# A change to a kernel

A Trainium2 kernel in raw Bass. Each change is traced through the code before it is run; then its result is given, and at the end why.

## The inputs

From the reference program:

~~~python
kernel_name = 'mk_gps_d1_gnn_r8_4cd7d1'
~~~

The reference program's inputs, by name, type and shape:

~~~text
x: float32 [6250, 256]
src: int32 [206250]
dst: int32 [206250]
L0_gnn_W: float32 [256, 256]
L0_gnn_a_l: float32 [1, 4, 64]
L0_gnn_a_r: float32 [1, 4, 64]
L0_mix_t: float32 [4]
L0_mix_w_qkv: float32 [256, 384]
L0_mix_mem_kv: float32 [2, 4, 32, 4]
L0_mix_w_out: float32 [128, 256]
L0_mix_b_out: float32 [256]
L0_mix_g_out: float32 [256]
L0_mix_g_pre: float32 [256]
L0_ffn_Wr: float32 [256, 8]
L0_ffn_br: float32 [8]
L0_ffn_ln_g: float32 [8, 256]
L0_ffn_ln_b: float32 [8, 256]
L0_ffn_W1: float32 [8, 256, 1024]
L0_ffn_b1: float32 [8, 1024]
L0_ffn_W2: float32 [8, 1024, 256]
L0_ffn_b2: float32 [8, 256]
~~~

## The kernel

This version passes the check below. Parts that the changes do not touch are left out, as marked.

~~~python
import concourse.bass as bass
from concourse import mybir
# ... lines 3 to 8 stand in the diff
AX = mybir.AxisListType.X
class Chain:
    def __init__(self, engine, sem):
        self.engine, self.sem, self.base, self.k, self.closed = engine, sem, 0, 0, True
    def turn(self, i, per):
        if self.closed:
            self.start, self.closed = self.base, False
        self.at, self.k, self.per = i * per + self.start, 0, per
        return self
    def straight(self):
        self.start = self.at = self.base
        self.k, self.per, self.closed = 0, None, False
        return self
    def link(self, instruction):
        self.k += 1
        instruction.then_inc(self.sem, 1)
        self.engine.wait_ge(self.sem, self.at + self.k)
    def tick(self, instruction):
        self.k += 1
        instruction.then_inc(self.sem, 1)
        return self.at + self.k
    def need(self, value):
        self.engine.wait_ge(self.sem, value)
    def publish(self, instruction, sem, count):
        instruction.then_inc(sem, 1)
        self.engine.wait_ge(sem, count)
    def done(self, turns):
        assert self.per in (None, self.k), (self.k, self.per)
        self.base, self.closed = self.start + turns * self.k, True
def first_then_rest(engine, turns, body):
    body(0)
    with engine.Fori(1, turns) as i:
        body(i)
def gps_layer_kernel(nc, x, src, dst, gnn_w, gnn_al, gnn_ar, mix_wqkv, mix_mem, mix_wout, mix_bout,
                     mix_gout, mix_gpre, wr, br, ln_g, ln_b, w1, b1, w2, b2, out):
    P = 128
    N, D = x.shape
    E = src.shape[0]
    NT = (N + P - 1) // P
    LAST = N - (NT - 1) * P
    HEADS, HD = gnn_al.shape[1], gnn_al.shape[2]
    HP = HD + 1
    KC = D // P
    EP = 125
    EC = E // EP
    assert EP * EC == E
    GT = 4
    G = GT * P
    UN = 6
    NG = (E + NT * (G - 1)) // G
    TURNS = (NG + UN - 1) // UN
    NG = TURNS * UN
    assert TURNS <= P
    NSLOT = NG * G
    COLBITS = 13
    assert NT * P <= 1 << COLBITS
    PADCOL = NT * P - 1
    PADREC = (P << COLBITS) + PADCOL
    TW = HEADS * HP + 6
    SK = 10
    STURNS = EC // SK
    assert SK * STURNS == EC
    MH, MD, MM = mix_mem.shape[1], mix_mem.shape[2], mix_mem.shape[3]
    HID = MH * MD
    QW = 3 * HID
    NE, FH = w1.shape[0], w1.shape[2]
# ... lines 75 to 79 left out
    slots = nc.dram_tensor("slots", [NSLOT, 1], I32).ap()
    table = nc.dram_tensor("table", [NT * P, TW], FP32).ap()
    top = ExitStack()
    def sem(name):
        return top.enter_context(nc.semaphore(name))
    def sb(stack, name, shape, dt=FP32):
        return stack.enter_context(nc.sbuf_tensor(name, shape, dt))
# ... lines 87 to 92 stand in the diff
        iota_row = sb(top, "iota_row", [P, P])
        iota_i = sb(top, "iota_i", [P, 1], I32)
        iota_p = sb(top, "iota_p", [P, 1])
        ones = sb(top, "ones", [P, P])
        hl = sb(top, "hl", [P, NT, HEADS])
        start_row = sb(top, "start_row", [P, NT])
        block_of = sb(top, "block_of", [1, NG], I32)
        acc = sb(top, "acc", [P, NT, HEADS * HP])
        binning_and_nodes(nc, locals())
        attention(nc, locals())
        experts(nc, locals())
def binning_and_nodes(nc, v):
    P, N, D, E, NT, LAST, HEADS, HD, HP, KC = (v[k] for k in ("P", "N", "D", "E", "NT", "LAST", "HEADS", "HD", "HP", "KC"))
# ... lines 106 to 112 stand in the diff
    with ExitStack() as s:
# ... lines 114 to 127 stand in the diff
        col_i = sb(s, "col_i", [NT, 1], I32)
        col_f = sb(s, "col_f", [NT, 1])
        start_col = sb(s, "start_col", [NT, 1])
        tri = sb(s, "tri", [P, P])
        giota = sb(s, "giota", [NT, NG])
        reached = giota
# ... lines 134 to 145 stand in the diff
                sp.dma_start(rows_i, v["src"].rearrange("(p c) -> p c", p=EP)).then_inc(sl, 16)
                sp.dma_start(cols_i, v["dst"].rearrange("(p c) -> p c", p=EP)).then_inc(sl, 16)
                sp.wait_ge(sc, 1)
                sp.dma_start(slots.rearrange("(p c) o -> p (c o)", p=P), padrec[:]).then_inc(sfill, 16)
# ... lines 150 to 159 left out
            def _(pool):
                pool.memset(padrec[:], PADREC).then_inc(sc, 1)
                pool.iota(iota_row[:], pattern=[[1, P]], base=0, channel_multiplier=0, allow_small_or_imprecise_dtypes=True).then_inc(sc, 1)
# ... lines 163 to 168 left out
            def _(dve):
                c = Chain(dve, sd)
                dve.wait_ge(sc, 7)
                dve.wait_ge(sl, 32)
                c.straight()
                c.link(dve.tensor_copy(iota_p[:], iota_i[:]))
                c.link(dve.tensor_scalar(ident[:], iota_row[:], iota_p[:], None, ALU.is_equal))
# ... lines 176 to 193 stand in the diff
                c.straight()
                c.link(dve.tensor_scalar(groups_i[:], ps_total[:, 0:NT], float(G - 1), None, ALU.add))
                c.link(dve.tensor_single_scalar(groups_i[:], groups_i[:], LG, ALU.logical_shift_right))
                c.link(dve.tensor_copy(groups_f[:], groups_i[:]))
                c.link(dve.tensor_tensor_scan(start_row[:], groups_f[:], zeros[:], 0.0, ALU.add, ALU.add))
                c.link(dve.tensor_tensor(start_row[:], start_row[:], groups_f[:], ALU.subtract))
                c.link(dve.scalar_tensor_tensor(before[:], start_row[0:EP, :], float(G), ps_before[:, 0:NT], ALU.mult, ALU.add))
                c.link(dve.tensor_scalar(col_i[:], ps_col[0:NT, 0:1], float(G - 1), None, ALU.add))
                c.link(dve.tensor_single_scalar(col_i[:], col_i[:], LG, ALU.logical_shift_right))
                c.publish(dve.tensor_copy(col_f[:], col_i[:]), sdv, 2)
                dve.wait_ge(spe, 2)
                c.link(dve.tensor_copy(start_col[:], ps_col[0:NT, 1:2]))
                c.done(1)
# ... lines 207 to 226 stand in the diff
                pe.matmul(ps_col[0:NT, 0:1], counts[:], ones[0:EP, 0:1], start=True, stop=True).then_inc(spe, 1)
                pe.wait_ge(sdv, 2)
# ... lines 229 to 234 stand in the diff
    EP, EC, G, NG, NSLOT, COLBITS, PADREC, SK, STURNS, TW = (v[k] for k in ("EP", "EC", "G", "NG", "NSLOT", "COLBITS", "PADREC", "SK", "STURNS", "TW"))
    MH, MD, MM, HID, QW, BIG, LN_EPS = (v[k] for k in ("MH", "MD", "MM", "HID", "QW", "BIG", "LN_EPS"))
    X, ident, identb, iota_row, iota_i, iota_p, ones, hl, acc = (v[k] for k in ("X", "ident", "identb", "iota_row", "iota_i", "iota_p", "ones", "hl", "acc"))
    sem, sb, pb, slots, table, records, qkv = (v[k] for k in ("sem", "sb", "pb", "slots", "table", "records", "qkv"))
    GW = HEADS * HD
    with ExitStack() as s:
        scratch = acc[:, :, :].rearrange("p a b -> p (a b)")
        used = [0]
        def carve(width):
            at = used[0]
            used[0] += width
            assert used[0] <= NT * HEADS * HP
            return scratch[:, at:at + width]
# ... lines 248 to 285 left out
        p5i = carve(1).bitcast(I32)
# ... lines 287 to 292 left out
        staged = sb(s, "staged", [EP, 2, 2, SK], I32)
        ps_t = [pb(s, f"ps_t{i}", [P, KC, P]) for i in range(2)]
        ps_g = [pb(s, f"ps_g{i}", [P, 512]) for i in range(2)]
        ps_q = [pb(s, f"ps_q{i}", [P, 512]) for i in range(2)]
        ps_c = pb(s, "ps_c", [P, 512])
        ps_m = pb(s, "ps_m", [P, 512])
# ... lines 299 to 303 left out
        S = {n: sem(n) for n in names}
        table_rows = table[:, 0:HEADS * HP].rearrange("(t p) c -> p t c", p=P)
        block = s.enter_context(nc.Block())
        @block.sync
        def _(sp):
            def turn(i, u):
                if not isinstance(i, int) or i > 0:
                    sp.wait_ge(S[f"scattered{u}"], i * 16 * SK)
                j = i * 2 + u
                sp.dma_start(staged[:, u, :, :], records[:, :, bass.ds(j * SK, SK)]).then_inc(S[f"records_staged{u}"], 16)
# ... lines 314 to 321 left out
        def _(pool):
            def turn(i, u):
                pool.wait_ge(S[f"records_staged{u}"], (i + 1) * 16)
                pool.sem_inc(S["records_taken"], 1)
                for k in range(SK):
                    pool.indirect_dma_start(slots, bass.IndirectOffsetOnAxis(staged[:, u, 0, k:k + 1], 0),
                                            staged[:, u, 1, k:k + 1], None).then_inc(S[f"scattered{u}"], 16)
# ... lines 329 to 336 left out
        def _(act):
# ... lines 338 to 396 left out
            def mix_tile(i, u):
# ... lines 398 to 403 left out
                act.activation(junk, ps_g[u][:, 0:D], ACT.Square, accum_out=n2[:, bass.ds(t, 1)]).then_inc(S["act_chain"], 1)
# ... lines 405 to 421 left out
        def _(dve):
# ... lines 423 to 449 left out
            for h in range(MH):
                ins = dve.tensor_scalar(blockm[:, h * MD:(h + 1) * MD], p5.to_broadcast([P, MD]), float(h), MD ** -0.5, ALU.is_equal, ALU.mult)
# ... lines 452 to 454 left out
            def tile(i, u):
# ... lines 456 to 468 left out
                dve.sem_inc(S["mask_made"], 1)
                c.publish(dve.copy_predicated(row_tile[:, u, :, 0:HD], nanmask.bitcast(I32).rearrange("p (h c) -> p h c", h=HEADS),
                                           ps_g[u][:, 0:GW].rearrange("p (h c) -> p h c", h=HEADS)), S["heads_kept"], t + 1)
                for n in range(2):
                    ins = dve.tensor_tensor(prod[:, n * GW:(n + 1) * GW].rearrange("p (h c) -> p h c", h=HEADS), row_tile[:, u, :, 0:HD],
# ... lines 474 to 510 left out
            parts = split.rearrange("p (t c) -> p t c", t=NT).bitcast(BF16)
# ... lines 512 to 543 left out
            with dve.Fori(0, NT) as t:
                c.turn(t, 2)
# ... lines 546 to 549 left out
            c.done(NT)
        @block.tensor
        def _(pe):
            def transposes(t, u):
                pe.wait_ge(S["normed"], t + 1)
                for k in range(KC):
                    ins = pe.transpose(ps_t[u][:, k, :], xn[:, u, k * P:(k + 1) * P], ident[:])
                ins.then_inc(S["transposed"], 1)
            def products(t, u):
# ... lines 559 to 561 left out
                for k in range(KC):
                    ins = pe.matmul(ps_q[u][:, 0:QW], xnt[:, u, k, :], w_all[:, k, GW:GW + QW], start=(k == 0), stop=(k == KC - 1))
                ins.then_inc(S["projected"], 1)
            def tile(i, u):
                t = i * 2 + u
                if not isinstance(i, int) or i > 0:
# ... lines 568 to 577 left out
            pe.transpose(ps_m[:, 0:P], kcol, ident[:]).then_inc(S["k_column_t"], 1)
# ... lines 579 to 581 left out
            pe.transpose(ps_m[0:MM, 256:256 + P], mem_e, ident[:])
            pe.transpose(ps_m[0:MM, 384:384 + P], mem_v, ident[:]).then_inc(S["mem_t"], 1)
            pe.wait_ge(S["mem_t_kept"], 1)
            pe.matmul(ps_c[:, 0:HID + 1], memkt[0:MM, :], memvt[0:MM, :], start=True, stop=False)
            def context(i, u):
                t = i * 2 + u
                pe.wait_ge(S["k_exp"], t + 1)
                pe.matmul(ps_c[:, 0:HID + 1], ktile[:, u, :], qkv[:, bass.ds(t, 1), 2 * HID:3 * HID + 1].rearrange("p a c -> p (a c)"),
                          start=False, stop=isinstance(i, int) and t == NT - 1).then_inc(S["k_used"], 1)
            with pe.Fori(0, NT // 2) as i:
# ... lines 592 to 597 left out
            pe.transpose(ps_m[:, 0:P], ctx_n, ident[:]).then_inc(S["context_t"], 1)
# ... lines 599 to 601 left out
            def mix_tile(i, u):
                t = i * 2 + u
                if not isinstance(i, int) or i > 0:
# ... lines 605 to 607 left out
                pe.transpose(ps_t[u][:, 0, :], qs[:, u, :], ident[:]).then_inc(S["q_t"], 1)
# ... lines 609 to 614 left out
            first_then_rest(pe, NT // 2, mix_pair)
            mix_tile(NT // 2, 0)
def attention(nc, v):
    P, N, D, NT, HEADS, HD, HP, G, GT, NG, UN, TURNS, COLBITS, TW, BIG, FAR = (v[k] for k in (
# ... lines 619 to 625 stand in the diff
    with ExitStack() as s:
        rank_t = sb(s, "rank_t", [TURNS, UN * G], BF16)
        columns = sb(s, "columns", [P, TURNS, TILES], I32)
        maxima = sb(s, "maxima", [P, NT, HEADS])
        left_parts = sb(s, "left_parts", [P, NT, 3, HEADS], BF16)
        pick = sb(s, "pick", [3 * HEADS, HEADS, P], BF16)
        with ExitStack() as s2:
            packed = sb(s2, "packed", [TURNS, UN * G], I32)
            packed_f = sb(s2, "packed_f", [TURNS, UN * G])
            shifted = sb(s2, "shifted", [TURNS, UN * G], I32)
            flat = sb(s2, "flat", [P, TURNS, TILES], I32)
            head_no = sb(s2, "head_no", [3 * HEADS, HEADS, P])
            part_i = sb(s2, "part_i", [P, 1], I32)
            part_f = sb(s2, "part_f", [P, 1])
            left_rest = sb(s2, "left_rest", [P, NT, HEADS])
            ps = [pb(s2, f"ps_slots{i}", [P, 512]) for i in range(UN)]
            loaded, ready, turned, chain, made = (sem(n) for n in ("slots_loaded", "packed_ready", "slots_turned", "slot_chain", "head_numbers"))
            block = s2.enter_context(nc.Block())
            @block.sync
            def _(sp):
                view = slots.rearrange("(i c) o -> i (c o)", i=TURNS)
                sp.dma_start(packed[0:MAIN, :], view[0:MAIN, :]).then_inc(loaded, 16)
                sp.dma_start(packed[MAIN:TURNS, :], view[MAIN:TURNS, :]).then_inc(loaded, 16)
# ... lines 649 to 654 left out
            def _(dve):
                c = Chain(dve, chain)
                c.straight()
                c.link(dve.tensor_single_scalar(part_i[:], iota_i[:], HEADS - 1, ALU.bitwise_and))
                c.link(dve.tensor_copy(part_f[:], part_i[:]))
                dve.wait_ge(made, 1)
                c.link(dve.tensor_scalar(pick[:], head_no[:], part_f[0:3 * HEADS, :], None, ALU.is_equal))
# ... lines 662 to 667 left out
                c.link(dve.tensor_single_scalar(shifted[:], packed[:], COLBITS, ALU.logical_shift_right))
# ... lines 669 to 673 left out
                c.link(dve.tensor_single_scalar(columns[:], flat[:], (1 << COLBITS) - 1, ALU.bitwise_and))
                c.done(1)
            @block.tensor
            def _(pe):
                pe.wait_ge(ready, 1)
                for u in range(UN):
                    for k in range(GT):
                        ins = pe.transpose(ps[u][:, k * TURNS:(k + 1) * TURNS], packed_f[:, (u * GT + k) * P:(u * GT + k + 1) * P],
                                           ident[0:TURNS, 0:TURNS])
                    ins.then_inc(turned, 1)
        with ExitStack() as s2:
            indices = sb(s2, "indices", [P, UN, GT], I32)
# ... lines 686 to 700 left out
            ps_pick = pb(s2, "ps_pick", [P, HEADS, G])
            ps_rank = pb(s2, "ps_rank", [P, G])
            ps_sum = pb(s2, "ps_sum", [P, 512])
            ps_turned = pb(s2, "ps_turned", [P, 2 * G], BF16)
# ... lines 705 to 711 stand in the diff
            block = s2.enter_context(nc.Block())
            def wait(engine, name, value):
                if not isinstance(value, int) or value > 0:
                    engine.wait_ge(S[name], value)
            def turns(engine, step, ahead):
                def turn(i):
                    for u in range(UN):
                        step(i, u)
                for u in range(-ahead, 0):
                    step(0, u)
                turn(0)
                with engine.Fori(1, TURNS - 1) as i:
                    turn(i)
                turn(TURNS - 1)
            def exists(g):
                return not isinstance(g, int) or 0 <= g < NG
            def later(i, u, n):
                return i + (u + n) // UN, (u + n) % UN
            @block.sync
# ... lines 731 to 737 stand in the diff
            def _(pool):
# ... lines 739 to 745 stand in the diff
            @block.scalar
            def _(act):
                def keep_logits(g, u):
# ... lines 749 to 751 left out
                def keep_in_row(g, u):
                    wait(act, "in_row_turned", g + 1)
                    wait(act, "summed", g - 2)
                    act.activation(in_row[:, u % 3, :, :].rearrange("p k r -> p (k r)"), ps_in_row, ACT.Copy).then_inc(S["in_row_kept"], 1)
                def row_masks(g, u):
                    wait(act, "rank_broadcast", g + 1)
                    wait(act, "largest_found", (g - 1) * HEADS)
                    act.activation(far[:, u % 2, :], ps_rank[:], ACT.Abs, bias=far_off[:], scale=FAR).then_inc(S["far_made"], 1)
                    wait(act, "far_made", g + 1)
                    wait(act, "edge_side_done", g - 1)
                    act.activation(in_row_t[:, u % 2, :], far[:, u % 2, :], ACT.Relu, bias=1.0, scale=-1.0).then_inc(S["in_row_t_made"], 1)
                act.wait_ge(S["far_off_made"], 1)
# ... lines 764 to 786 left out
            def _(dve):
# ... lines 788 to 791 left out
                dve.tensor_scalar(far_off[:], iota_p[:], -FAR, None, ALU.mult).then_inc(S["far_off_made"], 1)
                def maximum(g, u, b):
                    for h in range(HEADS):
# ... lines 795 to 801 stand in the diff
                    left = hl[:, bass.ds(b, 1), :].rearrange("p a h -> p (a h)")
                    parts = left_parts[:, bass.ds(b, 1), :, :].rearrange("p a t h -> p (a t) h")
                    so_far = maxima[:, bass.ds(b, 1), :].rearrange("p a h -> p (a h)")
                    new, side = new_max[:, u % 2, :], row_side[:, u % 2]
                    r.turn(g, 6)
                    wait(dve, "edge_side_done", g - 1)
                    dve.tensor_scalar(side[:, :, 0, :], parts, 1.0, None, ALU.mult)
                    wait(dve, "largest_found", (g + 1) * HEADS)
                    n = r.tick(dve.tensor_tensor(bound[:], largest[:], left, ALU.add))
                    yield
                    r.need(n)
                    n = r.tick(dve.scalar_tensor_tensor(bound[:], bound[:], 0.2, bound[:], ALU.mult, ALU.max))
                    yield
                    r.need(n)
                    n = r.tick(dve.tensor_tensor(new, bound[:], so_far, ALU.max))
                    yield
                    r.need(n)
                    n = r.tick(dve.tensor_copy(side[:, 0, 1, :], new))
                    yield
                    r.need(n)
# ... lines 822 to 824 left out
                    n = r.tick(dve.tensor_tensor(new, side[:, 0, 1, :], side[:, 1, 1, :], ALU.add))
                    yield
                    r.need(n)
# ... lines 828 to 831 left out
                    r.tick(dve.tensor_scalar(so_far, new, 1.0, None, ALU.mult))
                    yield
                def edge_steps(g, u):
                    heads = rows[:, u, :, 0:HEADS * HP].rearrange("p k (h c) -> p k h c", h=HEADS)
                    e.turn(g, 3)
                    wait(dve, "edge_side_done", g + 1)
                    n = e.tick(dve.tensor_reduce(edge_side[:].rearrange("p k v h -> p k (v h)"),
                                                 ps_edge.rearrange("p (k t c) -> p k c t", k=GT, t=3), AX, ALU.add))
                    yield
                    e.need(n)
                    wait(dve, "exp_made", g)
                    n = e.tick(dve.tensor_tensor(logit[:], heads[:, :, :, HD], edge_side[:, :, 0, :], ALU.add))
                    yield
                    e.need(n)
                    n = e.tick(dve.scalar_tensor_tensor(logit[:], logit[:], 0.2, logit[:], ALU.mult, ALU.max))
                    yield
                    e.need(n)
# ... lines 849 to 869 left out
                def step(i, u):
                    g = i * UN + u
                    if u == 0 and (not isinstance(g, int) or g > 0):
# ... lines 873 to 904 left out
                c.straight()
# ... lines 906 to 913 left out
            def _(pe):
                def broadcast_rank(i, u):
                    wait(pe, "far_made", i * UN + u)
                    pe.matmul(ps_rank[:], identb[0:TURNS, bass.ds(i, 1)].broadcast_to([TURNS, P]), rank_t[:, u * G:(u + 1) * G],
                              start=True, stop=True).then_inc(S["rank_broadcast"], 1)
                def turn_logits(i, u):
# ... lines 920 to 922 left out
                    wait(pe, "in_row_kept", g - 1)
                    for k in range(GT):
                        ins = pe.transpose(ps_lt[:, k * P:(k + 1) * P], rows[:, u, k, HEADS * HP:TW].bitcast(BF16), identb[:])
                    ins.then_inc(S["logits_turned"], 1)
                def turn_in_row(g, u):
                    wait(pe, "in_row_t_made", g + 1)
                    wait(pe, "in_row_kept", g)
                    wait(pe, "logits_t_kept", g + 1)
                    for k in range(GT):
                        ins = pe.transpose(ps_in_row[:, k * P:(k + 1) * P], in_row_t[:, u % 2, k * P:(k + 1) * P], identb[:])
                    ins.then_inc(S["in_row_turned"], 1)
# ... lines 934 to 938 left out
                def row_to_edge(g, u):
                    wait(pe, "row_side_made", g + 1)
                    wait(pe, "in_row_t_made", g + 1)
                    wait(pe, "logit_made", g)
                    for k in range(GT):
                        ins = pe.matmul(ps_edge[:, k * 6 * HEADS:(k + 1) * 6 * HEADS], in_row_t[:, u % 2, k * P:(k + 1) * P],
                                        row_side[:, u % 2].rearrange("p t v h -> p (t v h)"),
                                        start=True, stop=True)
                    ins.then_inc(S["edge_side_done"], 1)
                def sum_rows(g, u):
                    wait(pe, "messages_made", g + 1)
                    wait(pe, "in_row_kept", g + 1)
                    wait(pe, "last_messages_made", (g + 1) * HEADS * (GT - VT))
                    wait(pe, "acc_added", g)
                    for k in range(GT):
                        ins = pe.matmul(ps_sum[:, 0:HEADS * HP], in_row[:, u % 3, k, :], rows[:, u, k, 0:HEADS * HP],
                                        start=(k == 0), stop=(k == GT - 1))
                    ins.then_inc(S["summed"], 1)
# ... lines 957 to 967 left out
                    if exists(g):
                        sum_rows(g, u)
                turns(pe, step, 3)
# ... lines 971 to 977 stand in the diff
    EG = (2 * NT * P + NE * (SG - 1)) // SG
    EG += EG % 2
    in_slots = nc.dram_tensor("in_slots", [EG * SG, D], FP32).ap()
    out_slots = nc.dram_tensor("out_slots", [EG * SG, D], FP32).ap()
    with ExitStack() as s:
# ... lines 983 to 985 left out
        expert_of = sb(s, "expert_of", [1, EG], I32)
# ... lines 987 to 989 left out
        with ExitStack() as s2:
# ... lines 991 to 1000 left out
            count, before, start, groups_f = (sb(s2, n, [P, NE]) for n in ("f_count", "f_before", "f_start", "f_groups"))
            zero8 = sb(s2, "zero8", [P, NE])
            groups_i = sb(s2, "f_groups_i", [P, NE], I32)
# ... lines 1004 to 1009 left out
            ps_u = [pb(s2, f"ps_u{i}", [P, 512]) for i in range(2)]
            ps_l = [pb(s2, f"ps_l{i}", [P, 512]) for i in range(2)]
            ps_w = pb(s2, "ps_w", [P, 512])
            ps_s = pb(s2, "ps_s", [P, 512])
            names = ("f_loaded", "zeroed", "slots_cleared", "f_chain", "f_moments", "f_sigma", "u_made", "u_turned", "ut_kept", "logits_done",
                     "logits_kept", "logits_shifted", "prob_made", "counted", "count_summed", "weights_turned", "r_made", "router_misc")
            S = {n: sem(n) for n in names}
# ... lines 1017 to 1019 left out
            def _(sp):
# ... lines 1021 to 1029 left out
                assert rows % P == 0
# ... lines 1031 to 1063 left out
            def _(dve):
# ... lines 1065 to 1100 left out
                c.done(NT)
                dve.wait_ge(S["logits_kept"], NT)
                c.straight()
# ... lines 1104 to 1111 left out
                def choose(values, chosen, top):
                    c.link(dve.tensor_reduce(top, values, AX, ALU.max))
                    c.link(dve.tensor_tensor(chosen, values, each(top), ALU.is_equal))
                    c.link(dve.tensor_tensor(chosen, chosen, orders, ALU.mult))
                    c.link(dve.tensor_reduce(red[:], chosen, AX, ALU.max))
                    c.link(dve.tensor_tensor(chosen, each(red[:]), orders, ALU.is_equal))
# ... lines 1118 to 1124 left out
                c.publish(dve.tensor_reduce(count[:], rest[:].rearrange("p t e -> p e t"), AX, ALU.add), S["counted"], 1)
                dve.wait_ge(S["count_summed"], 1)
                c.link(dve.tensor_scalar(groups_i[:], ps_s[:, 16:16 + NE], float(SG - 1), None, ALU.add))
                c.link(dve.tensor_single_scalar(groups_i[:], groups_i[:], SG.bit_length() - 1, ALU.logical_shift_right))
# ... lines 1129 to 1131 left out
                c.link(dve.scalar_tensor_tensor(before[:], start[:], float(SG), ps_s[:, 0:NE], ALU.mult, ALU.add))
                for e in range(NE):
                    ins = dve.tensor_tensor_scan(pos[:, :, e], rest[:, :, e], rest[:, :, e], before[:, e:e + 1], ALU.add, ALU.max)
                c.link(ins)
# ... lines 1136 to 1145 left out
                c.done(1)
            @block.tensor
            def _(pe):
                pe.wait_ge(S["f_loaded"], 96)
                for n in range(2):
                    pe.transpose(ps_w[:, n * NE * KC:(n + 1) * NE * KC], gb_rows[:, n, :], ident[0:NE * KC, 0:NE * KC])
                pe.transpose(ps_w[:, 128:128 + NE * FC], b1_rows[:], ident[0:NE * FC, 0:NE * FC]).then_inc(S["weights_turned"], 1)
                def tile(i, u):
                    t = i * 2 + u
                    pe.wait_ge(S["u_made"], t + 1)
                    if not isinstance(i, int) or i > 0:
                        pe.wait_ge(S["logits_kept"], t - 1)
                    for k in range(KC):
                        ins = pe.transpose(ps_u[u][:, k * P:(k + 1) * P], u_tile[:, u, k * P:(k + 1) * P], ident[:])
                    ins.then_inc(S["u_turned"], 1)
# ... lines 1161 to 1169 left out
                pe.wait_ge(S["counted"], 1)
                pe.matmul(ps_s[:, 0:NE], tri[:], count[:], start=True, stop=True)
                pe.matmul(ps_s[:, 16:16 + NE], ones[:], count[:], start=True, stop=True).then_inc(S["count_summed"], 1)
        with ExitStack() as s2:
# ... lines 1174 to 1180 stand in the diff
                def tile(i, u):
                    t = i * 2 + u
                    tt = bass.ds(t, 1)
                    if not isinstance(i, int) or i > 0:
                        dve.wait_ge(S["d_ready"], t - 1)
                    dve.tensor_scalar(u_tile[:, u, :], X[:, tt, :].rearrange("p a c -> p (a c)"), mean1[:, tt], rstd1[:, tt],
                                      ALU.subtract, ALU.mult).then_inc(S["d_normed"], 1)
                    if not isinstance(i, int) or i > 0:
                        dve.wait_ge(S[f"dispatched{u}"], i * 32)
                    dve.tensor_scalar(slot_tile[:, u, :], slot_of[:, tt, :].rearrange("p a c -> p (a c)"), 1.0, None, ALU.mult)
                    dve.wait_ge(S["d_normed"], t + 1)
                    dve.tensor_scalar(v_tile[:, u, :], u_tile[:, u, :], mean2[:, tt], rstd2[:, tt], ALU.subtract, ALU.mult).then_inc(S["d_ready"], 1)
                def pair(i):
                    tile(i, 0)
                    tile(i, 1)
                first_then_rest(dve, NT // 2, pair)
                tile(NT // 2, 0)
            @block.gpsimd
# ... lines 1199 to 1205 stand in the diff
                with pool.Fori(0, NT // 2) as i:
                    tile(i, 0)
                    tile(i, 1)
                tile(NT // 2, 0)
                pool.wait_ge(S["dispatched0"], 32 * ((NT + 1) // 2))
                pool.wait_ge(S["dispatched1"], 32 * (NT // 2))
        with ExitStack() as s2:
# ... lines 1213 to 1215 left out
            xt = sb(s2, "xt", [P, 2, KC, SG])
            hid = sb(s2, "hid", [P, 2, FC, SG])
            slot_out = sb(s2, "slot_out", [P, 2, ST, D])
# ... lines 1219 to 1225 stand in the diff
                def turn(i):
                    step(i, 0)
                    step(i, 1)
                turn(0)
                with engine.Fori(1, EG // 2 - 1) as i:
                    turn(i)
                turn(EG // 2 - 1)
            def wait(engine, name, value):
                if not isinstance(value, int) or value > 0:
# ... lines 1235 to 1238 left out
            w2_view = w2.rearrange("e (k p) c -> p e k c", p=P)
            @block.sync
            def _(sp):
                def step(i, u):
# ... lines 1243 to 1255 stand in the diff
            def _(act):
                def step(i, u):
                    g = i * 2 + u
                    e = act.value_load(expert_of[0:1, bass.ds(g, 1)], min_val=0, max_val=NE - 1)
                    wait(act, "x_turned", g + 1)
                    wait(act, "hidden_done", (g - 1) * FC)
                    for k in range(KC):
                        ins = act.activation(xt[:, u, k, :], ps_x[u][:, k, :], ACT.Identity, bias=gains[:, 1, bass.ds(e * KC + k, 1)],
                                             scale=gains[:, 0, bass.ds(e * KC + k, 1)])
                    ins.then_inc(S["xt_made"], 1)
                    wait(act, "out_done", g - 1)
                    for f in range(FC):
                        wait(act, "hidden_done", g * FC + f + 1)
# ... lines 1269 to 1288 left out
            def _(pe):
                def turn_slots(i, u):
                    wait(pe, f"slots_in{u}", i * 16 + 16)
                    wait(pe, "xt_made", i * 2 + u - 1)
                    for k in range(KC):
                        for j in range(ST):
                            ins = pe.transpose(ps_x[u][:, k, j * P:(j + 1) * P], slot_in[:, u, j, k * P:(k + 1) * P], ident[:])
                    ins.then_inc(S["x_turned"], 1)
                turn_slots(0, 0)
                def step(i, u):
# ... lines 1299 to 1301 left out
                    wait(pe, "xt_made", g + 1)
                    for f in range(FC):
                        wait(pe, "gelu_done", g * FC + f - 1)
                        for k in range(KC):
                            ins = pe.matmul(ps_h[f % 2][:, 0:SG], w1_sb[:, u, k, f * P:(f + 1) * P], xt[:, u, k, :], start=(k == 0), stop=(k == KC - 1))
                        ins.then_inc(S["hidden_done"], 1)
                    if not isinstance(g, int) or g + 1 < EG:
# ... lines 1309 to 1312 left out
                    for j in range(ST):
                        for f in range(FC):
                            pe.matmul(ps_y[u][:, j, :], hid[:, u, f, j * P:(j + 1) * P], w2_sb[:, u, f, :], start=(f == 0), stop=False)
                        ins = pe.matmul(ps_y[u][:, j, :], ones[0:1, :], b2row[0:1, bass.ds(e * D, D)], start=False, stop=True)
                    ins.then_inc(S["out_done"], 1)
                turns(pe, step)
        with ExitStack() as s2:
            CB = 4
# ... lines 1321 to 1327 stand in the diff
                if not isinstance(value, int) or value > 0:
                    engine.wait_ge(S[name], value)
            def turns(engine, step):
                def turn(i):
                    for u in range(CB):
                        step(i, u)
                first_then_rest(engine, TURNS, turn)
                for u in range(NT - TURNS * CB):
                    step(TURNS, u)
            @block.scalar
            def _(act):
                def step(i, u):
                    wait(act, f"c_in{u}", i * 32)
                    act.activation(slot_tile[:, u, :], slot_of[:, bass.ds(i * CB + u, 1), :].rearrange("p a c -> p (a c)"), ACT.Copy).then_inc(S[f"c_staged{u}"], 1)
                turns(act, step)
            @block.gpsimd
            def _(pool):
# ... lines 1345 to 1351 stand in the diff
            @block.vector
            def _(dve):
                def step(i, u):
                    t = i * CB + u
                    xt_ = X[:, bass.ds(t, 1), :].rearrange("p a c -> p (a c)")
                    wait(dve, f"c_in{u}", i * 32 + 32)
                    dve.scalar_tensor_tensor(xt_, y[:, u, 0, :], weight[:, bass.ds(t, 1), 0], xt_, ALU.mult, ALU.add).then_inc(S["c_chain"], 1)
                    dve.wait_ge(S["c_chain"], t + 1)
                    dve.scalar_tensor_tensor(xt_, y[:, u, 1, :], weight[:, bass.ds(t, 1), 1], xt_, ALU.mult, ALU.add).then_inc(S["combined"], 1)
                turns(dve, step)
            @block.sync
            def _(sp):
                n = 0
                for t0 in range(0, NT - 1, 8):
                    m = min(8, NT - 1 - t0)
                    sp.wait_ge(S["combined"], t0 + m)
                    sp.dma_start(out[t0 * P:(t0 + m) * P, :].rearrange("(t p) f -> p t f", p=P), X[:, t0:t0 + m, :]).then_inc(S["stored"], 16)
                    n += 16
                sp.wait_ge(S["combined"], NT)
                sp.dma_start(out[(NT - 1) * P:N, :], X[0:LAST, NT - 1, :]).then_inc(S["stored"], 16)
                sp.wait_ge(S["stored"], n + 16)
# ... lines 1373 to 1393 left out
~~~

## The check

Each version is built for the chip and then run in the instruction-level simulator with its race detector on. The run must end, and the outputs must be finite and agree with the reference within bounds. A version can fail by a data race, a semaphore race, a deadlock, NaN or inf, wrong values, a read of memory that it has not written, or a refusal by the build. The simulator fills memory that was never written with NaN and refuses most reads of bytes that still belong to an earlier tile. The race detector takes semaphore waits and drains, with what follows from them, as order. Queue order serves between TensorE's matmuls and transposes, except in the row-tile case below; on another engine it does not order a compute instruction's write after an earlier compute instruction's read, whatever the distance. It also counts as data races, when nothing orders them, two engines on one PSUM bank and 32-partition quadrant, reads included; two matmuls from different row tiles of one tiling mode into one bank and quadrant; and two Pool instructions in which different Q7 cores both read or both write the same 16 partitions, the cores being counted from each operand's start partition. A wait on an engine's compute instruction covers its earlier compute instructions. Most reads of SBUF or PSUM bytes last written under another tensor's name are refused, padding included.

## Change 1, to the kernel above

~~~diff
--- before.py
+++ after.py
@@ -3,6 +3,7 @@
 from contextlib import ExitStack
 FP32 = mybir.dt.float32
 BF16 = mybir.dt.bfloat16
+FP16 = mybir.dt.float16
 I32 = mybir.dt.int32
 ALU = mybir.AluOpType
 ACT = mybir.ActivationFunctionType
@@ -87,6 +88,7 @@
     def pb(stack, name, shape, dt=FP32):
         return stack.enter_context(nc.psum_tensor(name, shape, dt))
     with top:
+        waits_passed = sem("waits_passed")
         X = sb(top, "X", [P, NT, D])
         ident = sb(top, "ident", [P, P])
         identb = sb(top, "identb", [P, P], BF16)
@@ -106,7 +108,7 @@
     EP, EC, G, NG, NSLOT, COLBITS, PADREC, SK, STURNS, TW = (v[k] for k in ("EP", "EC", "G", "NG", "NSLOT", "COLBITS", "PADREC", "SK", "STURNS", "TW"))
     MH, MD, MM, HID, QW, BIG, LN_EPS = (v[k] for k in ("MH", "MD", "MM", "HID", "QW", "BIG", "LN_EPS"))
     X, ident, identb, iota_row, iota_i, iota_p, ones, hl, start_row, block_of, acc = (v[k] for k in ("X", "ident", "identb", "iota_row", "iota_i", "iota_p", "ones", "hl", "start_row", "block_of", "acc"))
-    sem, sb, pb, slots, table = v["sem"], v["sb"], v["pb"], v["slots"], v["table"]
+    sem, sb, pb, slots, table, waits_passed = v["sem"], v["sb"], v["pb"], v["slots"], v["table"], v["waits_passed"]
     x = v["x"]
     LG = G.bit_length() - 1
     PAIR = MM
@@ -114,14 +116,21 @@
         records = sb(s, "records", [EP, 2, EC], I32)
         qkv = sb(s, "qkv", [P, NT, QW + 1])
         lists = acc[0:EP, :, :].rearrange("p a b -> p (a b)")
-        def edge_list(n, dt=FP32):
-            view = lists[:, n * EC:(n + 1) * EC]
-            return view if dt == FP32 else view.bitcast(dt)
+        def edge_list(n, dt):
+            view = lists[:, n * EC:(n + 1) * EC].bitcast(dt)
+            return view if dt == I32 else view.rearrange("p (u e) -> p u e", u=2)
         rows_i, cols_i, bins_i = (edge_list(n, I32) for n in range(3))
-        bin_f, mask, scan, rank = (edge_list(n) for n in range(3, 7))
-        part = edge_list(0)
+        masks, parts, scan_and_bin = (edge_list(n, FP16) for n in range(3, 6))
+        his = edge_list(0, FP16)
+        scan, bin_h = scan_and_bin[:, 0, :], scan_and_bin[:, 1, :]
+        assert EC <= 2048 and NT < P
+        HALF = 512
+        assert NSLOT // HALF <= 2048
         counts = sb(s, "counts", [EP, NT])
         before = sb(s, "before", [EP, NT])
+        before_i, half_i = (sb(s, n, [EP, NT], I32) for n in ("before_i", "half_i"))
+        before_hi, before_lo = (sb(s, n, [EP, NT]) for n in ("before_hi", "before_lo"))
+        ident_h, ident_half = (sb(s, n, [EP, EP], FP16) for n in ("ident_h", "ident_half"))
         groups_i = sb(s, "groups_i", [P, NT], I32)
         groups_f = sb(s, "groups_f", [P, NT])
         zeros = sb(s, "zeros", [P, NT])
@@ -134,12 +143,14 @@
         padrec = sb(s, "padrec", [P, NSLOT // P], I32)
         block_f = sb(s, "block_f", [1, NG])
         sl, sc, sd, spe, sdv, sfill = (sem(n) for n in ("edges_loaded", "constants_made", "list_chain", "counts_summed", "counts_ready", "slots_filled"))
+        parts_made, parts_added, bases_made, bases_added = (sem(n) for n in ("parts_made", "parts_added", "bases_made", "bases_added"))
         x_loaded = sem("x_loaded")
         with ExitStack() as s2:
             ps_before = pb(s2, "ps_before", [EP, 512])
             ps_total = pb(s2, "ps_total", [P, 512])
             ps_col = pb(s2, "ps_col", [P, 512])
             ps_block = pb(s2, "ps_block", [P, 512])
+            ps_slot = pb(s2, "ps_slot", [EP, 2048])
             block = s2.enter_context(nc.Block())
             @block.sync
             def _(sp):
@@ -176,18 +187,32 @@
                 c.link(dve.tensor_copy(identb[:], ident[:]))
                 c.link(dve.tensor_scalar(tri[:], iota_row[:], iota_p[:], None, ALU.is_gt))
                 c.link(dve.tensor_single_scalar(bins_i, rows_i, 7, ALU.logical_shift_right))
-                c.link(dve.tensor_copy(bin_f, bins_i))
+                c.link(dve.tensor_copy(bin_h, bins_i))
+                c.link(dve.tensor_copy(ident_h[:], ident[0:EP, 0:EP]))
+                c.link(dve.tensor_scalar(ident_half[:], ident[0:EP, 0:EP], float(HALF), None, ALU.mult))
                 c.link(dve.tensor_scalar(bins_i, rows_i, P - 1, COLBITS, ALU.bitwise_and, ALU.logical_shift_left))
                 c.link(dve.tensor_tensor(records[:, 1, :], bins_i, cols_i, ALU.bitwise_or))
-                c.link(dve.memset(rank, 0.0))
-                c.link(dve.memset(counts[:], 0.0))
                 c.link(dve.memset(start_row[:], 0.0))
                 c.link(dve.memset(qkv[:, :, QW:QW + 1], 1.0))
                 c.done(1)
-                with dve.Fori(0, NT) as b:
-                    c.turn(b, 1)
-                    c.link(dve.tensor_scalar(mask, bin_f, iota_row[0:EP, bass.ds(b, 1)], None, ALU.is_equal, ALU.add,
-                                             accum_out=counts[:, bass.ds(b, 1)]))
+                c.straight()
+                c.link(dve.tensor_scalar(masks[:, 0, :], bin_h, iota_row[0:EP, 0:1], None, ALU.is_equal))
+                c.done(1)
+                def rank_edges(b, u):
+                    c.turn(b, 3)
+                    counted = c.tick(dve.tensor_tensor_scan(scan, masks[:, u, :], masks[:, u, :], 0.0, ALU.add, ALU.max))
+                    c.tick(dve.tensor_scalar(masks[:, 1 - u, :], bin_h, iota_row[0:EP, bass.ds(b + 1, 1)], None, ALU.is_equal))
+                    c.need(counted)
+                    if not isinstance(b, int) or b >= 2:
+                        dve.wait_ge(parts_added, b - 1)
+                    dve.tensor_tensor(parts[:, u, :], scan, masks[:, u, :], ALU.mult).then_inc(parts_made, 1)
+                    c.link(dve.tensor_scalar(counts[:, bass.ds(b, 1)], scan[:, EC - 1:EC], 1.0, None, ALU.mult))
+                rank_edges(0, 0)
+                rank_edges(1, 1)
+                with dve.Fori(1, NT // 2) as i:
+                    rank_edges(i * 2, 0)
+                    rank_edges(i * 2 + 1, 1)
+                rank_edges(NT - 1, 0)
                 c.done(NT)
                 dve.nop().then_inc(sdv, 1)
                 dve.wait_ge(spe, 1)
@@ -207,20 +232,48 @@
                 c.straight()
                 c.publish(dve.tensor_scalar(reached[:], giota[:], start_col[:], None, ALU.is_ge), sdv, 3)
                 c.done(1)
-                with dve.Fori(0, NT) as b:
-                    c.turn(b, 4)
-                    c.link(dve.tensor_scalar(mask, bin_f, iota_row[0:EP, bass.ds(b, 1)], None, ALU.is_equal))
-                    c.link(dve.tensor_tensor_scan(scan, mask, mask, before[:, bass.ds(b, 1)], ALU.add, ALU.max))
-                    c.link(dve.tensor_tensor(part, scan, mask, ALU.mult))
-                    c.link(dve.tensor_tensor(rank, rank, part, ALU.add))
-                c.done(NT)
+                c.straight()
+                c.link(dve.tensor_copy(before_i[:], before[:]))
+                c.link(dve.tensor_single_scalar(half_i[:], before_i[:], HALF.bit_length() - 1, ALU.logical_shift_right))
+                c.link(dve.tensor_copy(before_hi[:], half_i[:]))
+                c.link(dve.tensor_single_scalar(half_i[:], before_i[:], HALF - 1, ALU.bitwise_and))
+                c.link(dve.tensor_copy(before_lo[:], half_i[:]))
+                dve.wait_ge(parts_added, NT)
+                def spread_base(b, u):
+                    if not isinstance(b, int) or b >= 2:
+                        dve.wait_ge(bases_added, b - 1)
+                    at = bass.ds(b, 1)
+                    dve.tensor_scalar(his[:, u, :], bin_h, iota_row[0:EP, at], before_hi[:, at], ALU.is_equal, ALU.mult)
+                    dve.tensor_scalar(masks[:, u, :], bin_h, iota_row[0:EP, at], before_lo[:, at], ALU.is_equal, ALU.mult).then_inc(bases_made, 1)
+                spread_base(0, 0)
+                spread_base(1, 1)
+                with dve.Fori(1, NT // 2) as i:
+                    spread_base(i * 2, 0)
+                    spread_base(i * 2 + 1, 1)
+                spread_base(NT - 1, 0)
+                c.done(1)
                 dve.wait_ge(spe, 3)
                 c.straight()
-                c.link(dve.tensor_scalar(records[:, 0, :], rank, -1.0, None, ALU.add))
+                dve.wait_ge(bases_added, NT)
+                c.link(dve.tensor_scalar(records[:, 0, :], ps_slot[:, 0:EC], -1.0, None, ALU.add))
                 c.link(dve.tensor_scalar(block_of[:], ps_block[0:1, 0:NG], -1.0, None, ALU.add))
                 c.done(1)
             @block.tensor
             def _(pe):
+                def add(weights, values, start, stop):
+                    for c0 in range(0, EC, 512):
+                        c1 = min(c0 + 512, EC)
+                        ins = pe.matmul(ps_slot[:, c0:c1], weights, values[:, c0:c1], start=start, stop=stop)
+                    return ins
+                def add_rank(b, u, start=False):
+                    pe.wait_ge(parts_made, b + 1)
+                    add(ident_h[:], parts[:, u, :], start, False).then_inc(parts_added, 1)
+                add_rank(0, 0, start=True)
+                add_rank(1, 1)
+                with pe.Fori(1, NT // 2) as i:
+                    add_rank(i * 2, 0)
+                    add_rank(i * 2 + 1, 1)
+                add_rank(NT - 1, 0)
                 pe.wait_ge(sdv, 1)
                 pe.matmul(ps_before[:, 0:NT], tri[0:EP, 0:EP], counts[:], start=True, stop=True)
                 pe.matmul(ps_total[:, 0:NT], ones[0:EP, :], counts[:], start=True, stop=True)
@@ -229,6 +282,16 @@
                 pe.matmul(ps_col[0:NT, 1:2], tri[0:NT, 0:NT], col_f[:], start=True, stop=True).then_inc(spe, 1)
                 pe.wait_ge(sdv, 3)
                 pe.matmul(ps_block[0:1, 0:NG], ones[0:NT, 0:1], reached[:], start=True, stop=True).then_inc(spe, 1)
+                def add_base(b, u, stop=False):
+                    pe.wait_ge(bases_made, b + 1)
+                    add(ident_half[:], his[:, u, :], False, False)
+                    add(ident_h[:], masks[:, u, :], False, stop).then_inc(bases_added, 1)
+                add_base(0, 0)
+                add_base(1, 1)
+                with pe.Fori(1, NT // 2) as i:
+                    add_base(i * 2, 0)
+                    add_base(i * 2 + 1, 1)
+                add_base(NT - 1, 0, stop=True)
         nodes(nc, {**v, **locals()})
 def nodes(nc, v):
     P, N, D, E, NT, LAST, HEADS, HD, HP, KC = (v[k] for k in ("P", "N", "D", "E", "NT", "LAST", "HEADS", "HD", "HP", "KC"))
@@ -619,7 +682,7 @@
         "P", "N", "D", "NT", "HEADS", "HD", "HP", "G", "GT", "NG", "UN", "TURNS", "COLBITS", "TW", "BIG", "FAR"))
     X, ident, identb, iota_row, iota_i, iota_p, ones, hl, block_of, acc = (v[k] for k in (
         "X", "ident", "identb", "iota_row", "iota_i", "iota_p", "ones", "hl", "block_of", "acc"))
-    sem, sb, pb, slots, table = v["sem"], v["sb"], v["pb"], v["slots"], v["table"]
+    sem, sb, pb, slots, table, waits_passed = v["sem"], v["sb"], v["pb"], v["slots"], v["table"], v["waits_passed"]
     TILES = UN * GT
     VT = GT // 2
     MAIN = TURNS // 16 * 16
@@ -705,7 +768,7 @@
             ps_row_side = pb(s2, "ps_row_side", [P, 512])
             ps_lt, ps_in_row, ps_edge = ps_turned[0:3 * HEADS, 0:G], ps_turned[:, G:2 * G], ps_row_side[:, 0:GT * 6 * HEADS]
             names = ([f"indices_staged{u}" for u in range(UN)] + [f"gathered{u}" for u in range(UN)] +
-                     ["indices_taken", "staging_passed", "far_off_made", "maximum_passed", "rank_broadcast", "far_made", "in_row_t_made", "in_row_turned", "in_row_kept",
+                     ["far_off_made", "rank_broadcast", "far_made", "in_row_t_made", "in_row_turned", "in_row_kept",
                       "logits_turned", "logits_t_kept", "picked", "largest_found", "edge_chain", "row_chain", "finish_chain", "row_side_made", "delta_made",
                       "scale_made", "edge_side_done", "logit_made", "exp_made", "messages_made", "last_messages_made", "parts_cleared", "summed", "acc_scaled", "acc_added"])
             S = {n: sem(n) for n in names}
@@ -731,7 +794,7 @@
             def _(sp):
                 def step(i, u):
                     wait(sp, f"gathered{u}", i * 16 * GT)
-                    sp.sem_inc(S["staging_passed"], 1)
+                    sp.sem_inc(waits_passed, 1)
                     sp.dma_start(indices[:, u, :], columns[:, bass.ds(i, 1), u * GT:(u + 1) * GT].rearrange("p a k -> p (a k)")).then_inc(S[f"indices_staged{u}"], 16)
                 turns(sp, step, 0)
             @block.gpsimd
@@ -739,7 +802,7 @@
                 def step(i, u):
                     wait(pool, f"indices_staged{u}", i * 16 + 16)
                     wait(pool, "summed", (i - 1) * UN + u + 1)
-                    pool.sem_inc(S["indices_taken"], 1)
+                    pool.sem_inc(waits_passed, 1)
                     for k in range(GT):
                         pool.indirect_dma_start(rows[:, u, k, :], None, table, bass.IndirectOffsetOnAxis(indices[:, u, k:k + 1], 0)).then_inc(S[f"gathered{u}"], 16)
                 turns(pool, step, 0)
@@ -795,7 +858,7 @@
                         wait(dve, "picked", g * HEADS + h + 1)
                         if h == 0:
                             wait(dve, "far_made", g + 1)
-                        dve.sem_inc(S["maximum_passed"], 1)
+                        dve.sem_inc(waits_passed, 1)
                         dve.tensor_tensor_reduce(masked[:, h, :], ps_pick[:, h, :], far[:, u % 2, :], 1.0, -BIG, ALU.subtract, ALU.max,
                                                  largest[:, h:h + 1]).then_inc(S["largest_found"], 1)
                 def row_steps(g, u, b):
@@ -971,7 +1034,7 @@
 def experts(nc, v):
     P, N, D, NT, LAST, KC, NE, FH, FC, LN_EPS = (v[k] for k in ("P", "N", "D", "NT", "LAST", "KC", "NE", "FH", "FC", "LN_EPS"))
     X, ident, identb, iota_row, iota_i, iota_p, ones = (v[k] for k in ("X", "ident", "identb", "iota_row", "iota_i", "iota_p", "ones"))
-    sem, sb, pb = v["sem"], v["sb"], v["pb"]
+    sem, sb, pb, waits_passed = v["sem"], v["sb"], v["pb"], v["waits_passed"]
     w1, w2, wr, br, b1, b2, ln_g, ln_b, out = (v[k] for k in ("w1", "w2", "wr", "br", "b1", "b2", "ln_g", "ln_b", "out"))
     SG = 256
     ST = SG // P
@@ -1174,7 +1237,7 @@
             u_tile = sb(s2, "d_u", [P, 2, D])
             v_tile = sb(s2, "d_v", [P, 2, D])
             slot_tile = sb(s2, "d_slot", [P, 2, 2], I32)
-            S = {n: sem(n) for n in ("d_normed", "d_ready", "d_taken", "dispatched0", "dispatched1")}
+            S = {n: sem(n) for n in ("d_normed", "d_ready", "dispatched0", "dispatched1")}
             block = s2.enter_context(nc.Block())
             @block.vector
             def _(dve):
@@ -1199,7 +1262,7 @@
             def _(pool):
                 def tile(i, u):
                     pool.wait_ge(S["d_ready"], i * 2 + u + 1)
-                    pool.sem_inc(S["d_taken"], 1)
+                    pool.sem_inc(waits_passed, 1)
                     for n in range(2):
                         pool.indirect_dma_start(in_slots, bass.IndirectOffsetOnAxis(slot_tile[:, u, n:n + 1], 0), v_tile[:, u, :],
                                                 None).then_inc(S[f"dispatched{u}"], 16)
@@ -1219,7 +1282,7 @@
             ps_x = [pb(s2, f"ps_x{i}", [P, KC, SG]) for i in range(2)]
             ps_h = [pb(s2, f"ps_h{i}", [P, 512]) for i in range(2)]
             ps_y = [pb(s2, f"ps_y{i}", [P, ST, D]) for i in range(2)]
-            S = {n: sem(n) for n in ("w1_in0", "w1_in1", "w2_in0", "w2_in1", "slots_in0", "slots_in1", "sp_passed", "x_turned", "xt_made", "hidden_done",
+            S = {n: sem(n) for n in ("w1_in0", "w1_in1", "w2_in0", "w2_in1", "slots_in0", "slots_in1", "x_turned", "xt_made", "hidden_done",
                                      "gelu_done", "out_done", "out_kept", "slots_out0", "slots_out1")}
             block = s2.enter_context(nc.Block())
             def turns(engine, step):
@@ -1243,13 +1306,13 @@
                     g = i * 2 + u
                     e = sp.value_load(expert_of[0:1, bass.ds(g, 1)], min_val=0, max_val=NE - 1)
                     wait(sp, "x_turned", g - 1)
-                    sp.sem_inc(S["sp_passed"], 1)
+                    sp.sem_inc(waits_passed, 1)
                     sp.dma_start(slot_in[:, u, :, :], in_view[:, bass.ds(g, 1), :, :].rearrange("p a j c -> p (a j) c")).then_inc(S[f"slots_in{u}"], 16)
                     wait(sp, "hidden_done", (g - 1) * FC)
-                    sp.sem_inc(S["sp_passed"], 1)
+                    sp.sem_inc(waits_passed, 1)
                     sp.dma_start(w1_sb[:, u, :, :], w1_view[:, bass.ds(e, 1), :, :].rearrange("p a k f -> p (a k) f")).then_inc(S[f"w1_in{u}"], 16)
                     wait(sp, "out_done", g - 1)
-                    sp.sem_inc(S["sp_passed"], 1)
+                    sp.sem_inc(waits_passed, 1)
                     sp.dma_start(w2_sb[:, u, :, :], w2_view[:, bass.ds(e, 1), :, :].rearrange("p a k c -> p (a k) c")).then_inc(S[f"w2_in{u}"], 16)
                 turns(sp, step)
             @block.scalar
@@ -1321,7 +1384,7 @@
             slot_all = sb(s2, "c_slot", [P, NT, 2], I32)
             slot_tile = sb(s2, "c_slots", [P, CB, 2], I32)
             y = sb(s2, "c_y", [P, CB, 2, D])
-            S = {n: sem(n) for n in ["c_chain", "c_taken", "combined", "c_ready", "stored"] + [f"c_staged{u}" for u in range(CB)] + [f"c_in{u}" for u in range(CB)]}
+            S = {n: sem(n) for n in ["c_chain", "combined", "c_ready", "stored"] + [f"c_staged{u}" for u in range(CB)] + [f"c_in{u}" for u in range(CB)]}
             block = s2.enter_context(nc.Block())
             TURNS = NT // CB
             def wait(engine, name, value):
@@ -1345,7 +1408,7 @@
                 def step(i, u):
                     wait(pool, f"c_staged{u}", i + 1)
                     wait(pool, "combined", (i - 1) * CB + u + 1)
-                    pool.sem_inc(S["c_taken"], 1)
+                    pool.sem_inc(waits_passed, 1)
                     for n in range(2):
                         pool.indirect_dma_start(y[:, u, n, :], None, out_slots, bass.IndirectOffsetOnAxis(slot_tile[:, u, n:n + 1], 0)).then_inc(S[f"c_in{u}"], 16)
                 turns(pool, step)
~~~

### Trace

1. Hunks in the diff's order.
- `FP16` alias added. `waits_passed = sem("waits_passed")` on `top`, unpacked in three functions.
- Lists in `acc`: `masks`, `parts`, `scan_and_bin` are fp16 halves of lists 3, 4, 5, and `his` of list 0. `bin_f`, `mask`, `rank` and `part` go.
- Small tensors: `before_i`, `half_i`, `before_hi`, `before_lo`, `ident_h`, `ident_half`.
- Semaphores `parts_made`, `parts_added`, `bases_made`, `bases_added`; PSUM `ps_slot` [EP, 2048].
- Vector setup: fp16 bins and identities are made; memsets of `rank` and `counts` go.
- Vector loop one becomes `rank_edges`; loop two becomes a base split and `spread_base`; `records` now reads `ps_slot`.
- Tensor queue: `add_rank` before the counts matmuls, `add_base` after `ps_block`.
- Six marker semaphores (`indices_taken`, `staging_passed`, `maximum_passed`, `d_taken`, `sp_passed`, `c_taken`) replaced by `waits_passed`.

2. Views. `lists[:, n * EC:(n + 1) * EC].bitcast(dt)` turns EC words into 2·EC halves, and `"p (u e) -> p u e"` gives two rows of EC. Highest list is 5, where the old code reached 6, so `acc` is large enough. `his` lies over `rows_i`: the last read of `rows_i` is the linked `bins_i` `tensor_scalar`, long before `spread_base`. `bin_h` is copied from `bins_i` before `bins_i` is reused, and each is a `c.link`. All bytes are under `acc`'s name.

3. Space. `ps_slot` is 2048·4 = 8 KiB per partition, four banks; with the four one-bank tensors it makes eight, exactly the PSUM. `nodes` opens its banks after `s2` has closed. is about space: SBUF growth is about four [EP, NT] tensors and two of 250 bytes, roughly 1.5 KB. Semaphores: five added, six removed, all on `top`, so the count falls by one.

4. Shapes. The passing `tile(NT // 2, 0)` tails require NT odd. NT·128 ≤ 8192 gives NT ≤ 63 as an odd number, so `NT < P` holds. TURNS ≤ 128 and UN = 6 give NSLOT // 512 = NG ≤ 768, so that assertion holds. `EC <= 2048` depends on E, which is 206250: EC is 1650, so it holds.

5. `rank_edges`, b = 0. `masks[0]` is made by a link. The scan ticks base+1, `masks[1]` for b = 1 ticks base+2, and `c.need(counted)` waits base+1. Can the mask's increment meet that wait instead of the scan's? The Trainium skill's PSUM page gives the Vector queue as strict FIFO, and both increments come from that engine, the scan first; the value base+1 is the scan's. Then the product writes `parts[0]`, and the count link waits base+3. k is 3, matching `c.turn(b, 3)`.

6. b = 1: the scan overwrites `scan`, and the new mask overwrites `masks[0]`, both read by b = 0's product. Is that write after read ordered? The product has no wait of its own, but the count instruction follows it and `c.link` waits on it; a wait on a compute instruction covers the earlier compute instructions of that engine. It also covers the mask made ahead. Closed for every b.

7. Middle, b = 30, u = 0: `parts[0]` was read by the matmuls of b = 28. The wait is `parts_added` ≥ 29, reached when b = 28's last matmul completes. `add_rank(30)` waits `parts_made` ≥ 31, which b = 30's product supplies. For NT = 63 the loop `Fori(1, 31)` covers b = 2 to 61, then b = 62 with u = 0; parity holds. The last trip reads `iota_row` column 63, within 128. `c.done(NT)` advances the base by 3·NT.

8. `counts` lost its memset: is any column unwritten? Every b writes its own column from `scan[:, EC - 1:EC]`, which is the total of the 0/1 mask. The last link completes before the `nop` raises `sdv`.

9. Matmul operands. `ident_h` [125, 125] and values [125, ≤512] are both fp16, output fp32 at partition 0. Chunks start at multiples of 512 fp32, so each is one bank. b = 0 has `start=True` in every chunk; all later ones are false. Could another `start=True` clear these bits meanwhile? The Trainium skill (PSUM) limits the clear to one 2 KiB bank, and `ps_before`, `ps_total`, `ps_col` and `ps_block` are in other banks. The final `add_base(NT - 1, 0, stop=True)` closes all chunks. `ident_h` and `ident_half` are linked before the first `parts_made`.

10. Deadlock across phases. Tensor: all `add_rank`, then `sdv` 1, `spe` 1, `sdv` 2, `spe` 2, `sdv` 3, `spe` 3, then `add_base`. Vector: ranks, `sdv` 1, wait `spe` 1, `sdv` 2, wait `spe` 2, `sdv` 3, then bases. Nothing in `spread_base` needs more than earlier `add_base` trips, and `spe` 3 is issued before those. No cycle.

11. `spread_base`. The five base steps are linked, `half_i` reuse included. At b = 2, `bases_added` ≥ 1 means b = 0's two matmul sets are done, which frees `his[0]` and `masks[0]`. `bases_made` is on the second write and covers the first on the in-order queue. At b = 0 and 1, the old mask accesses are covered by the last rank link. Both pointer scalars are fp32 [EP, 1], and every operand starts at partition 0.

12. Values. Old rank for an edge was `before` plus its running count. Now Σ `parts` gives the count, `ident_half` gives 512·(before >> 9), and `ident_h` gives before & 511. fp16 holds integers to 2048 exactly: counts ≤ EC ≤ 2048, high parts ≤ 768, low parts < 512. Only the matching bin is nonzero, so the fp32 sum is exact, and −1.0 gives the same slot.

13. Reading `ps_slot`: the Vector engine waits `bases_added` ≥ NT, after the last matmul in every bank. No matmul follows in that block, so no collision with its read of `ps_block` either. The read spans banks; the Trainium skill's advanced page says one instruction may read several PSUM banks. Output is int32 in SBUF.

14. Does the fp16 scan lose accuracy or meet a builder refusal? Its integers are exact in fp16, and the vector arithmetic is fp32 inside. The skill does not say whether a builder check applies to a scan; this stays a residual risk.

15. `waits_passed` is raised by several engines. Is there a wait that different increments could meet? No printed line waits on it, and the printed waits on the removed names are none. It is never cleared between phases in the printed lines. Its total is at most a few thousand for NG ≤ 768 with HEADS increments per group. `locals()` carries it to all callees.

16. Weighing. No ordering gap, uninitialised read or arithmetic loss was found. The riskiest new access is the mask written ahead into the buffer the previous product read, closed by `c.link(dve.tensor_scalar(counts[:, bass.ds(b, 1)], ...))`. The fp16 scan's acceptance is the remaining doubt. The forecast is a pass.

Verdict before the run: it passes the check (chance of passing: 84 in 100).

### Result

The version passed the check.

## Why change 1 passed

A near version failed with a data race:

~~~text
RaceCondition: Single-core race (core 0)
WRITE(acc) without proper synchronization with prior op READ(acc) which is DVE instruction #16, but this WRITE is only synchronized with DVE instructions through #15.
Prior Instruction I-110 : DVE TensorTensor wait:S[list_chain]>=14 out=[dt.float16@acc_set+13200:[[25480, 125], [1, 1650]]] in=[dt.float16@acc_set+16500:[[25480, 125], [1, 1650]], dt.float16@acc_set+9900:[[25480, 125], [1, 1650]]] op=AluOpType.mult  update:S[parts_made]++1
[cut]
~~~

From that version to this one:

~~~diff
--- before.py
+++ after.py
@@ -200,13 +200,12 @@
                 c.done(1)
                 def rank_edges(b, u):
-                    c.turn(b, 2)
+                    c.turn(b, 3)
                     counted = c.tick(dve.tensor_tensor_scan(scan, masks[:, u, :], masks[:, u, :], 0.0, ALU.add, ALU.max))
-                    next_mask = c.tick(dve.tensor_scalar(masks[:, 1 - u, :], bin_h, iota_row[0:EP, bass.ds(b + 1, 1)], None, ALU.is_equal))
+                    c.tick(dve.tensor_scalar(masks[:, 1 - u, :], bin_h, iota_row[0:EP, bass.ds(b + 1, 1)], None, ALU.is_equal))
                     c.need(counted)
                     if not isinstance(b, int) or b >= 2:
                         dve.wait_ge(parts_added, b - 1)
                     dve.tensor_tensor(parts[:, u, :], scan, masks[:, u, :], ALU.mult).then_inc(parts_made, 1)
-                    dve.tensor_scalar(counts[:, bass.ds(b, 1)], scan[:, EC - 1:EC], 1.0, None, ALU.mult)
-                    c.need(next_mask)
+                    c.link(dve.tensor_scalar(counts[:, bass.ds(b, 1)], scan[:, EC - 1:EC], 1.0, None, ALU.mult))
                 rank_edges(0, 0)
                 rank_edges(1, 1)
~~~

The place most likely to break is the write-after-read on `scan` and the mask halves. Trip b's product `dve.tensor_tensor(parts[:, u, :], scan, masks[:, u, :], ALU.mult)` reads both; trip b+1's scan overwrites `scan`, and its mask written ahead overwrites `masks[:, u, :]`. The product increments only `parts_made`, which the Vector queue never waits on.

What holds it is `c.link(dve.tensor_scalar(counts[:, bass.ds(b, 1)], scan[:, EC - 1:EC], 1.0, None, ALU.mult))`. The count is issued after the product and the queue waits for its increment; by the check's rule a wait on an engine's compute instruction covers its earlier compute instructions.

The near version had no increment on the count and ended the trip with `c.need(next_mask)`, a wait on an instruction issued before the product. Its message fits: the prior read is I-110, the fp16 `mult` that updates `parts_made`, DVE instruction #16, while the later write is synchronized only through #15. The message does not print the writer; likely it is the next trip's scan or mask. The deciding rule, that queue order does not order a write after an earlier read on this engine, is stated with the check, and the message applies it.

`c.turn(b, 3)` counts the added tick, so the chain's values stay right.

The trace in hindsight. Step 6 decided it: it asked whether the overwrite of `scan` and `masks` is ordered after the product, and closed it with the count's link. The message shows that exact gap where the link is missing.

Step 4's "NG ≤ 768" stands on recount: TURNS ≤ 128 and UN = 6 bound NG by 768, and NSLOT // 512 = NG holds because G = 512, so the assertion follows. 

Step 4 took EC = 1650 from the inputs; the message's `[1, 1650]` gives the same. Step 14's doubt over the fp16 scan is settled for the build by the pass; the chip is not run. Step 15 spoke only of printed lines.

To carry over. When an in-order Vector loop gains work made one trip ahead, check that each trip has a wait or a drain that covers the last reader of the buffers the next trip overwrites: a wait on that reader or on a compute instruction issued after it covers it, a wait on one issued before it does not.
